# A change to a kernel

A Trainium2 kernel in raw Bass. Each change is traced through the code before it is run; then its result is given, and at the end why.

## The inputs

From the reference program:

~~~python
kernel_name = 'mk_vit_tower_d2_tok_img256_r4_1a9884'
~~~

The reference program's inputs, by name, type and shape:

~~~text
x: float32 [128, 128, 64, 3]
L0_tok_ln0_g: float32 [192]
L0_tok_ln0_b: float32 [192]
L0_tok_ln1_g: float32 [128]
L0_tok_ln1_b: float32 [128]
L0_tok_conv1_w: float32 [128, 128, 5, 3]
L0_tok_conv1_b: float32 [128]
L0_tok_conv2_w: float32 [128, 128, 5, 2]
L0_tok_conv2_b: float32 [128]
L0_tok_conv3_w: float32 [256, 128, 5, 2]
L0_tok_conv3_b: float32 [256]
L0_tok_out_w: float32 [128, 64]
L0_tok_out_b: float32 [64]
L0_attn_conv_w: float32 [64, 64, 5]
L0_attn_conv_b: float32 [64]
L0_attn_sqrt_beta: float32 [1, 1, 64]
L0_attn_ln_w: float32 [64]
L0_attn_ln_b: float32 [64]
L0_attn_q_w: float32 [64, 64]
L0_attn_q_b: float32 [64]
L0_attn_k_w: float32 [64, 64]
L0_attn_k_b: float32 [64]
L0_attn_v_w: float32 [64, 64]
L0_attn_v_b: float32 [64]
L0_attn_out_w: float32 [64, 64]
L0_attn_out_b: float32 [64]
L0_attn_gammas: float32 [8, 1, 1]
L0_ffn_router_w: float32 [8, 64]
L0_ffn_w1: float32 [8, 64, 64]
L0_ffn_b1: float32 [8, 64]
L0_ffn_w2: float32 [8, 64, 64]
L0_ffn_b2: float32 [8, 64]
L1_attn_W_Q: float32 [256, 64]
L1_attn_W_K: float32 [64, 64]
L1_attn_W_V: float32 [64, 64]
L1_attn_wq: float32 [4, 64]
L1_attn_wk: float32 [64]
L1_attn_wv: float32 [64]
L1_attn_Wg0: float32 [64, 128]
L1_attn_bg0: float32 [64]
L1_attn_Wg1: float32 [64, 128]
L1_attn_bg1: float32 [64]
L1_attn_Wout: float32 [64, 128]
L1_attn_bout: float32 [64]
L1_ffn_route_id: int32 [64]
L1_ffn_Wi: float32 [128, 64]
L1_ffn_bi: float32 [128]
L1_ffn_Wr: float32 [2, 16, 128, 128]
L1_ffn_br: float32 [2, 16, 128]
L1_ffn_Ws: float32 [2, 1, 128, 128]
L1_ffn_bs: float32 [2, 1, 128]
L1_ffn_Wo: float32 [64, 128]
L1_ffn_bo: float32 [64]
~~~

## The kernel

This version passes the check below. Parts that the changes do not touch are left out, as marked.

~~~python
from contextlib import ExitStack
import concourse.bass as bass
import numpy as np
from concourse import mybir
F32 = mybir.dt.float32
BF16 = mybir.dt.bfloat16
I32 = mybir.dt.int32
ALU = mybir.AluOpType
ACT = mybir.ActivationFunctionType
AX_X = mybir.AxisListType.X
B, T, J, D = 128, 128, 64, 64
PAIRS = B // 2
# ... lines 13 to 17 left out
NH1, C1, WIN, ROT = 4, 64, 16, 16
QB = 32
NBLK = 2 * T // QB
# ... lines 21 to 23 left out
def after(eng, sem, count):
    if isinstance(count, int) and count <= 0:
        return
    eng.wait_ge(sem, count)
def after_all(eng, carrier, *waits):
    for sem, n in waits:
        after(eng, sem, n)
    if any(not isinstance(n, int) for _, n in waits):
        carrier()
def each_pair(eng, depth, body, unroll=2):
    peel = max(unroll, -(-depth // unroll) * unroll)
    for t in range(peel):
        body(t, t % unroll, lambda d, t=t: 0 <= t - d)
    with eng.Fori(peel, PAIRS - unroll + 1, unroll) as i:
        for k in range(unroll):
            body(i + k if k else i, k, lambda d: True)
    for t in range(PAIRS, PAIRS + depth):
        body(t, t % unroll, lambda d, t=t: t - d < PAIRS)
def last(count):
    return min(count, PAIRS) if isinstance(count, int) else count
def tower(nc, a, out):
    ctx = ExitStack()
    with ctx:
        def sb(name, shape, dt=F32, c=ctx):
            return c.enter_context(nc.sbuf_tensor(name, shape, dt))
# ... lines 49 to 56 left out
        psum = ctx.enter_context(nc.psum_tensor("psum", [128, 8, 512], F32))
        h_all = sb("h_all", [128, PAIRS, 2, D])
        ident = sb("ident", [128, 128])
# ... lines 60 to 95 left out
        self.nc, self.a, self.out, self.sb, self.sem = nc, a, out, sb, sem
        self.psum, self.h_all, self.ident = psum, h_all, ident
def token_stage(st, c):
    nc, a, psum, h_all, ident = st.nc, st.a, st.psum, st.h_all, st.ident
    def sb(n, s, dt=F32):
        return st.sb(n, s, dt, c)
# ... lines 102 to 106 left out
    bias = sb("conv_bias", [128, 4])
    ln0 = sb("ln0", [128, 2, 3, J])
    ln1 = sb("ln1", [128, 2, 2, J])
# ... lines 110 to 128 left out
    stats = sb("stats_t", [128, 8, 6])
    mv = sb("mv_t", [128, 8, 2])
    lnv = sb("lnv_t", [128, 8])
    rstd = sb("rstd_t", [128, 8])
    p1, p2, p3, pT, pO = (psum[:, k] for k in range(5))
# ... lines 134 to 143 left out
    res_turned, resT_ready, projected, h_written = sem("res_turned"), sem("resT_ready"), sem("projected"), sem("h_written")
# ... lines 145 to 148 left out
    with nc.Block() as block:
        @block.sync
        def _(sp):
            for dst, src in consts:
                sp.dma_start(dst, src).then_inc(loaded, 16)
            def body(t, par, live):
                if live(0) and not (isinstance(t, int) and t >= PAIRS):
                    after(sp, scaled, t - 1)
                    sp.dma_start(xin[:, par], a["x"][bass.ds(2 * t, 2)].rearrange("g t k -> t g k")).then_inc(x_loaded[par], 16)
# ... lines 158 to 165 left out
        def _(dve):
            def carry():
# ... lines 168 to 175 left out
            def body(t, par, live):
                q = 1 - par
                last = None
                if live(0) and not (isinstance(t, int) and t >= PAIRS):
                    after(dve, x_loaded[par], (t // 2 + 1) * 16 if isinstance(t, int) else (t + (2 - par)) * 8)
                    for g in range(2):
                        last = dve.bn_stats(stats[:, g], xin[:, par, g])
                if live(2):
                    after(dve, act1, t - 1)
                    for g in range(2):
                        last = dve.bn_stats(stats[:, 2 + g], y1[:, par, :, g])
                if live(4):
                    after(dve, act2, t - 3)
                    for g in range(2):
                        last = dve.bn_stats(stats[:, 4 + g], y2[:, par, :, g])
                if live(6):
                    after(dve, act3, t - 5)
                    for g in range(2):
                        last = dve.bn_stats(stats[:, 6 + g], y3[:, par, g])
                if last is not None:
# ... lines 196 to 198 left out
                    for k in slots:
                        for g in (2 * k, 2 * k + 1):
                            last = dve.bn_aggr(mv[:, g], stats[:, g])
                    last.then_inc(var_ready, 1)
                    dve.wait_ge(var_ready, t + 1)
                    last = None
                    for k, (src, dst, gam) in enumerate(((xin[:, par].rearrange("p g (j w) -> p w g j", w=3), s0, ln0),
                                                         (y1[:, par], s1, ln0), (y2[:, par], s2, ln1))):
                        if k in slots:
                            for g in range(2):
                                last = dve.scalar_tensor_tensor(out=dst[:, :, g], in0=src[:, :, g], scalar=mv[:, 2 * k + g, 0:1],
# ... lines 210 to 220 left out
                    for k, (src, dst, gam) in enumerate(((s0, cin1, ln0), (s1, cin2, ln0), (s2, cin3, ln1))):
                        if k in slots:
                            for g in range(2):
                                last = dve.scalar_tensor_tensor(out=dst[:, par, :, g, 2:2 + J], in0=src[:, :, g], scalar=rstd[:, 2 * k + g:2 * k + g + 1],
                                                                in1=gam[:, 1], op0=ALU.mult, op1=ALU.add)
                    if 3 in slots:
                        after(dve, res_turned, t - 7)
                        for g in range(2):
                            last = dve.tensor_scalar(resn[:, par, g], y3[:, par, g].rearrange("p h j -> p (h j)"), mv[:, 6 + g, 0:1], rstd[:, 6 + g:7 + g],
# ... lines 230 to 238 left out
        def _(act):
            act.preload_act_table_set("natural_log_exp_and_others")
            act.wait_ge(loaded, 16 * len(consts))
            def body(t, par, live):
                q = 1 - par
                if live(6) if isinstance(t, int) and t >= PAIRS else True:
                    act.wait_ge(var_ready, t + 1)
                    act.activation(lnv[:], mv[:, :, 1], ACT.Ln, bias=EPS).then_inc(ln_done, 1)
                    act.wait_ge(ln_done, t + 1)
                    act.activation(rstd[:], lnv[:], ACT.Exp, scale=-0.5).then_inc(rstd_ready, 1)
                if live(1):
                    after(act, conv1_done, t)
                    after(act, normed, t - 0)
                    act.activation(y1[:, q], c1, ACT.Relu, bias=bias[:, 0:1]).then_inc(act1, 1)
                if live(3):
                    after(act, conv2_done, t - 2)
                    act.activation(y2[:, q], c2, ACT.Relu, bias=bias[:, 1:2]).then_inc(act2, 1)
                if live(7):
                    after(act, res_turned, t - 6)
                    after(act, projected, t - 8)
                    act.activation(resT[:, q].rearrange("p (s g t) -> p g s t", s=2, g=2),
                                   pT[:, 0:256].rearrange("p (g s t) -> p g s t", g=2, s=2), ACT.Copy).then_inc(resT_ready, 1)
                if live(5):
                    after(act, conv3_done, t - 4)
                    act.activation(y3[:, q, :, 0], c3[:, 0], ACT.Relu, bias=bias[:, 2:3])
                    act.activation(y3[:, q, :, 1], c3[:, 1], ACT.Relu, bias=bias[:, 3:4]).then_inc(act3, 1)
            each_pair(act, 8, body)
        @block.tensor
        def _(pe):
# ... lines 268 to 273 left out
            def body(t, par, live):
# ... lines 275 to 310 left out
def distance_attention_stage(st, c):
    nc, a, psum, h_all, ident = st.nc, st.a, st.psum, st.h_all, st.ident
    def sb(n, s, dt=F32):
        return st.sb("at_" + n, s, dt, c)
# ... lines 315 to 328 left out
    hcur = sb("hcur", [128, 2, D])
    xh = sb("xh", [128, 2, 128])
    xT = sb("xT", [65, 2, 4 + T])
    hidn = sb("hidn", [128, 2, 128])
    hT = sb("hT", [65, 2, T])
    QT = sb("QT", [128, 2, 2 * T])
    KT = sb("KT", [128, 2, 4, 2 * T])
# ... lines 336 to 346 left out
    stats, mv, lnv, rstd = sb("stats", [128, 4, 6]), sb("mv", [128, 4, 2]), sb("lnv", [128, 4]), sb("rstd", [128, 4])
    S2 = [psum[:, 3 * p:3 * p + 3].rearrange("p b n -> p (b n)") for p in range(2)]
    X, Y = psum[:, 6], psum[:, 7]
# ... lines 350 to 364 left out
    with nc.Block() as block:
# ... lines 366 to 378 left out
        def _(dve):
            def carry():
# ... lines 381 to 408 left out
            def body(t, par, live):
                p0, p1 = par % 2, 1 - par % 2
# ... lines 411 to 425 left out
                    dve.tensor_copy(hcur[:], h_all[:, bass.ds(t, 1)].rearrange("p u s d -> p (u s) d")).then_inc(s["h_copied"], 1)
# ... lines 427 to 484 left out
                if live(4):
                    after(dve, s["out_done"], t - 3)
                    hv = h_all[:, bass.ds(t - 4, 1)].rearrange("p u s d -> p (u s) d")
                    dve.tensor_tensor(hv, X[:, 0:128].rearrange("p (s d) -> p s d", s=2), hv, ALU.add).then_inc(s["h_written"], 1)
# ... lines 489 to 497 left out
        def _(act):
# ... lines 499 to 514 left out
            def body(t, par, live):
                p0, p1 = par % 2, 1 - par % 2
# ... lines 517 to 538 left out
                if live(1):
                    after(act, s["x1_ready"], t)
                    act.activation(E[:, p1], E[:, p1], ACT.Exp).then_inc(s["e1_ready"], 1)
                if live(0):
                    after(act, s["var2"], t + 1)
                    act.activation(lnv[:, 2:4], mv[:, 2:4, 1], ACT.Ln, bias=1e-12).then_inc(s["ln2"], 1)
                    after(act, s["ln2"], t + 1)
                    act.activation(rstd[:, 2:4], lnv[:, 2:4], ACT.Exp, scale=-0.5).then_inc(s["rstd2"], 1)
                if live(3):
                    turned(t, 2)
                if live(4):
                    after(act, s["a_turned"], t - 3)
                    act.activation(aT[0:64].rearrange("p s n -> p (s n)"), X[0:64, 0:256], ACT.Copy).then_inc(s["aT_ready"], 1)
                if live(3):
                    turned(t, 3)
                if live(0):
                    after(act, s["hid_turned"], t + 1)
                    act.activation(hT[0:64].rearrange("p g (s t) -> p s g t", s=2),
                                   X[0:64, 0:256].rearrange("p (s g t) -> p s g t", s=2, g=2), ACT.Copy).then_inc(s["hT_ready"], 1)
                    after(act, s["q_done"], t + 1)
                    after(act, s["s_done"], t)
                    act.activation(QT[:].rearrange("p s n -> p (s n)"), Y, ACT.Copy).then_inc(s["q_ready"], 1)
# ... lines 561 to 564 left out
                    ins.then_inc(s["k_ready"], 1)
# ... lines 566 to 568 left out
                if live(2):
                    after(act, s["x2_ready"], t - 1)
                    after(act, s["pt_turned"], (t - 2) * 4)
                    act.activation(P[:], E[:, p0], ACT.Exp).then_inc(s["p_ready"], 1)
            each_pair(act, 4, body, 4)
        @block.tensor
        def _(pe):
# ... lines 576 to 580 left out
            def turn(t, r):
                if r == 0:
                    after(pe, s["p_ready"], t - 2)
                    after(pe, s["k_ready"], last(t))
                else:
                    after(pe, s["pt_ready"], (t - 3) * 4 + r)
                for n in range(4):
                    h = 4 * (r % 2) + n
                    base = HALF * h if r < 2 else SL + T * h
                    i = pe.transpose(Y[:, 128 * n:128 * n + 128], P[:, base:base + 128], ident[:])
                i.then_inc(s["pt_turned"], 1)
            def body(t, par, live):
                p0 = par % 2
                if live(0):
# ... lines 595 to 598 left out
                    i.then_inc(s["x_turned"], 1)
# ... lines 600 to 632 left out
                if live(4):
# ... lines 634 to 637 left out
                    i.then_inc(s["out_done"], 1)
# ... lines 639 to 647 left out
                if live(3):
# ... lines 649 to 656 left out
                    i.then_inc(s["pv_done"], 1)
                if live(0):
# ... lines 659 to 669 left out
                    i.then_inc(s["s_done"], 1)
            each_pair(pe, 4, body, 4)
def mixture_stage(st, c):
    nc, a, psum, h_all, ident = st.nc, st.a, st.psum, st.h_all, st.ident
    def sb(n, s, dt=F32):
        return st.sb("moe_" + n, s, dt, c)
# ... lines 676 to 680 left out
    hcur, hnew = sb("hcur", [128, 2, D]), sb("hnew", [128, 2, D])
    tok = sb("tok", [128, 2, 128])
    tokT, xT = sb("tokT", [128, 2, 2 * T]), sb("xT", [128, 2 * T])
# ... lines 684 to 688 left out
    stats, mv, lnv, rstd = sb("stats", [128, 2, 6]), sb("mv", [128, 2, 2]), sb("lnv", [128, 2]), sb("rstd", [128, 2])
# ... lines 690 to 696 left out
    with nc.Block() as block:
# ... lines 698 to 702 left out
        def _(dve):
            def carry():
                dve.tensor_copy(scrap[:], ident[:, 0:1])
            dve.wait_ge(loaded, 16 * len(consts))
            def body(t, par, live):
                q = 1 - par
                if live(0):
                    dve.tensor_copy(hcur[:], h_all[:, bass.ds(t, 1)].rearrange("p u s d -> p (u s) d")).then_inc(s["h_copied"], 1)
# ... lines 711 to 713 left out
                    i.then_inc(s["stats1"], 1)
# ... lines 715 to 717 left out
                    i.then_inc(s["var1"], 1)
# ... lines 719 to 725 left out
                if live(0):
# ... lines 727 to 738 left out
                    i.then_inc(s["max_done"], 1)
# ... lines 740 to 743 left out
                    dve.tensor_tensor(d12[:], m8[:, :, 1], m8[:, :, 0], ALU.subtract).then_inc(s["d_done"], 1)
# ... lines 745 to 751 left out
                    dve.tensor_scalar(den[:], e12[:], 1.0, None, ALU.add).then_inc(s["den_done"], 1)
# ... lines 753 to 755 left out
                    dve.tensor_tensor(w12[:, 1], w12[:, 0], e12[:], ALU.mult).then_inc(s["w2_done"], 1)
# ... lines 757 to 762 left out
                    dve.tensor_tensor(tok[:, :, 96:96 + NEXP], eq[:, 0], eq[:, 1], ALU.add).then_inc(s["lg_ready2"], 1)
                if live(1):
                    after(dve, s["down_done"], t)
                    hv = h_all[:, bass.ds(t - 1, 1)].rearrange("p u s d -> p (u s) d")
                    dve.tensor_tensor(hv, pY[:, 0:128].rearrange("p (s d) -> p s d", s=2), hv, ALU.add).then_inc(s["h_written"], 1)
            each_pair(dve, 1, body)
        @block.scalar
        def _(act):
            act.wait_ge(loaded, 16 * len(consts))
            def body(t, par, live):
                q = 1 - par
                if live(0):
                    act.preload_act_table_set("natural_log_exp_and_others")
                    after(act, s["var1"], t + 1)
                    act.activation(lnv[:], mv[:, :, 1], ACT.Ln, bias=EPS).then_inc(s["ln1"], 1)
                    after(act, s["ln1"], t + 1)
                    act.activation(rstd[:], lnv[:], ACT.Exp, scale=-0.5).then_inc(s["rstd1"], 1)
                    after(act, s["t_turned"], t + 1)
                    act.activation(xT[:], pX[:, 0:256], ACT.Copy).then_inc(s["xT_ready"], 1)
                    after(act, s["d_done"], t + 1)
                    act.activation(e12[:], d12[:], ACT.Exp).then_inc(s["e_done"], 1)
                    after(act, s["w_turned"], t + 1)
                    act.activation(tokT[:, par], pW[:, 0:256], ACT.Copy).then_inc(s["tokT_ready"], 1)
                    after(act, s["up_done"], t + 1)
                    after(act, s["down_done"], t)
                    for k in range(2):
                        i = act.activation(G[:, 2 * k:2 * k + 2].rearrange("p e n -> p (e n)"), pH[:, k], ACT.Gelu)
                    i.then_inc(s["gelu_done"], 1)
            each_pair(act, 1, body)
        @block.tensor
        def _(pe):
            pe.wait_ge(loaded, 16 * len(consts))
            def body(t, par, live):
                q = 1 - par
                if live(0):
                    after(pe, s["t_ready"], t + 1)
                    after(pe, s["lg_ready"], t)
                    for k in range(2):
                        i = pe.transpose(pX[:, 128 * k:128 * k + 128], tok[:, k], ident[:])
                    i.then_inc(s["t_turned"], 1)
                if live(1):
                    after(pe, s["g_ready"], t)
                    after(pe, s["h_written"], t - 1)
# ... lines 806 to 811 left out
                if live(0):
                    after(pe, s["xT_ready"], t + 1)
                    for k in range(2):
                        i = pe.matmul(pX[:, 8 * k:8 * k + 8], xT[:, 128 * k:128 * k + 128], router[:], start=True, stop=True)
# ... lines 816 to 818 left out
                    for k in range(2):
                        i = pe.transpose(pW[:, 128 * k:128 * k + 128], tok[:, k], ident[:])
# ... lines 821 to 825 left out
                    i.then_inc(s["up_done"], 1)
                    for e in range(NP):
                        i = pe.matmul(pC[:, e // 2, 256 * (e % 2):256 * (e % 2) + 256], sel[:, e], tokT[:, par], start=True, stop=True)
                    i.then_inc(s["cb_done"], 1)
            each_pair(pe, 1, body)
def window_attention_stage(st, c):
    nc, a, psum, h_all, ident = st.nc, st.a, st.psum, st.h_all, st.ident
    def sb(n, s, dt=F32):
        return st.sb("wa_" + n, s, dt, c)
    def sem(n):
        return st.sem("wa_" + n)
    NG = NH1 + 2
    W = NG * C1
    PIECES = [(0, 0, 16, 0, 32), (1, 0, 0, 16, 48), (2, 0, 0, 48, 16), (2, 1, 16, 0, 32), (3, 1, 0, 16, 48)]
    wqkv, wn = sb("wqkv", [D, W]), sb("wn", [128, W])
    cosq, sinq = sb("cosq", [128, 2 * NG, 8]), sb("sinq", [128, 2 * NG, 8])
    coso, sino = sb("coso", [128, NBLK, 8]), sb("sino", [128, NBLK, 8])
    mask, identb = sb("mask", [128, NBLK * KW], BF16), sb("identb", [128, 128], BF16)
    wg, wo4 = sb("wg", [C1, NH1, 65]), sb("wo4", [64, 2, D])
# ... lines 845 to 851 stand in the diff
    mx, P0 = sb("mx", [128, NBLK]), sb("P0", [128, NBLK, KW])
    PZ, PT = sb("PZ", [128, len(PIECES), 2, 192]), sb("PT", [128, len(PIECES) * 2, 128])
    rs, os = sb("rs", [128, NBLK]), sb("os", [128, NBLK * C1 + 64])
    OT = sb("OT", [65, 2, NH1, 128])
    stats, mv, lnv, rstd = sb("stats", [128, 2, 6]), sb("mv", [128, 2, 2]), sb("lnv", [128, 2]), sb("rstd", [128, 2])
# ... lines 857 to 863 stand in the diff
    loaded, zeroed, fold, fold_mm = sem("loaded"), sem("zeroed"), sem("fold"), sem("fold_mm")
    consts = [(wqkv[:], a["w_qkv"]), (wn[:], a["w_norm"].partition_broadcast(128)), (cosq[:], a["c_cosq"]), (sinq[:], a["c_sinq"]),
              (coso[:], a["c_coso"]), (sino[:], a["c_sino"]), (sq[:, 0], a["c_maskw"]),
              (wg[:], a["w_g"]), (wo4[:], a["w_o"]), (mrow[:], a["w_bout"])]
    with nc.Block() as block:
        @block.sync
        def _(sp):
            for dst, src in consts:
                sp.dma_start(dst, src).then_inc(loaded, 16)
        @block.gpsimd
        def _(pool):
            for k, (buf, v) in enumerate(((x[:], 0.0), (qkv[:, :, :, W:W + 1], 1.0), (KT[:], 0.0), (PZ[:], 0.0), (os[:], 0.0), (OT[64:65], 1.0))):
                pool.memset(buf, v).then_inc(zeroed, 1)
                pool.wait_ge(zeroed, k + 1)
        @block.vector
        def _(dve):
            def carry():
                dve.tensor_copy(scrap[:], ident[:, 0:1])
            dve.wait_ge(loaded, 16 * len(consts))
            dve.wait_ge(zeroed, 6)
            dve.tensor_copy(mask[:], sq[:, 0]).then_inc(fold, 1)
# ... lines 885 to 971 stand in the diff
            act.wait_ge(loaded, 16 * len(consts))
# ... lines 973 to 1020 stand in the diff
            pe.wait_ge(zeroed, 6)
            for h in range(NH1):
# ... lines 1023 to 1092 stand in the diff
        return st.sb("rf_" + n, s, dt, c)
    def sem(n):
        return st.sem("rf_" + n)
    wi, ws, wo = sb("wi", [D, HID]), sb("ws", [128, 2, HID + 1]), sb("wo", [HID, D])
    bi, bo, ones = sb("bi", [HID, 1]), sb("bo", [1, D]), sb("ones", [1, 128])
    eye = sb("eye", [128, 2, HID + 1])
    ri, rf, rv, rw, rx = sb("ri", [1, PAIRS], I32), sb("rf", [1, PAIRS]), sb("rv", [1, PAIRS]), sb("rw", [1, PAIRS]), sb("rx", [1, PAIRS], I32)
    wsel, weff = sb("wsel", [128, 2, 2, HID + 1]), sb("weff", [128, 2, 2, HID + 1])
    hcur, x, xT = sb("hcur", [128, 2, D]), sb("x", [128, 2, 128]), sb("xT", [D, 2 * T])
    H1, H2, H3 = sb("H1", [HID, 2, 2 * T]), sb("H2", [HID, 2 * T]), sb("H3", [HID, 2 * T])
    fin = sb("fin", [128, 2, 2, D])
    stats, mv, lnv, rstd = sb("stats", [128, 2, 6]), sb("mv", [128, 2, 2]), sb("lnv", [128, 2]), sb("rstd", [128, 2])
    scrap = sb("scrap", [128, 1])
    pX, pA, pB, pC, pO = (psum[:, k] for k in range(5))
    names = """h_copied stats1 var1 ln1 rstd1 x_ready x_turned xT_ready in_done H1_ready l1_done H2_ready l2_done H3_ready
               out_done fin_ready weff_ready""".split()
    s = {n: sem(n) for n in names}
    loaded, zeroed, fold = sem("loaded"), sem("zeroed"), sem("fold")
    w_loaded, stored = [sem("w_loaded0"), sem("w_loaded1")], [sem("stored0"), sem("stored1")]
    consts = [(wi[:], a["r_wi"]), (ws[:], a["r_ws"]), (wo[:], a["r_wo"]), (bi[:], a["r_bi"]), (bo[:], a["r_bo"]), (eye[:], a["c_eye"]), (ri[:], a["r_route"])]
    def count16(t, par):
        return (t // 2 + 1) * 16 if isinstance(t, int) else (t + (2 - par)) * 8
    with nc.Block() as block:
        @block.sync
        def _(sp):
# ... lines 1118 to 1120 left out
            def body(t, par, live):
                q = 1 - par
                if live(0):
                    after(sp, s["weff_ready"], t - 1)
                    n = sp.value_load(rx[0:1, bass.ds(t, 1)], min_val=0, max_val=NRT)
                    sp.dma_start(wsel[:, par].rearrange("p l n -> p (l n)"), a["r_wr"][bass.ds(n, 1)].rearrange("e p n -> (e p) n")).then_inc(w_loaded[par], 16)
            each_pair(sp, 0, body)
        @block.gpsimd
        def _(pool):
# ... lines 1130 to 1133 left out
            def body(t, par, live):
                after(pool, s["fin_ready"], t + 1)
                for g in range(2):
                    pool.dma_start(out[bass.ds(2 * t + g, 1)].rearrange("b (s t) d -> t (b s) d", s=2), fin[64 * g:64 * g + 64, par]).then_inc(stored[par], 16)
            each_pair(pool, 0, body)
# ... lines 1139 to 1141 left out
        def _(dve):
            def carry():
                dve.tensor_copy(scrap[:], ident[:, 0:1])
# ... lines 1145 to 1154 left out
            link(dve.tensor_tensor(rv[:], rv[:], rw[:], ALU.mult))
            link(dve.scalar_tensor_tensor(out=rf[:], in0=rf[:], scalar=float(-NRT), in1=rv[:], op0=ALU.add, op1=ALU.mult))
            link(dve.tensor_scalar(rx[:], rf[:], float(NRT), None, ALU.add))
            link(dve.tensor_tensor(ws[:], ws[:], eye[:], ALU.add))
            def body(t, par, live):
                q = 1 - par
                if live(0):
                    after(dve, w_loaded[par], count16(t, par))
                    after(dve, s["H3_ready"], t - 1)
                    dve.tensor_tensor(weff[:, par], wsel[:, par], ws[:], ALU.add).then_inc(s["weff_ready"], 1)
                    after(dve, s["x_ready"], t)
                    dve.tensor_copy(hcur[:], h_all[:, bass.ds(t, 1)].rearrange("p u s d -> p (u s) d")).then_inc(s["h_copied"], 1)
                    after(dve, s["h_copied"], t + 1)
                    for k in range(2):
                        i = dve.bn_stats(stats[:, k], hcur[:, k])
                    i.then_inc(s["stats1"], 1)
                    after_all(dve, carry, (s["stats1"], t + 1))
                    for k in range(2):
                        i = dve.bn_aggr(mv[:, k], stats[:, k])
                    i.then_inc(s["var1"], 1)
# ... lines 1175 to 1178 left out
                    i.then_inc(s["x_ready"], 1)
                if live(2):
# ... lines 1181 to 1183 left out
                    dve.tensor_tensor(fin[:, par], pO[:, 0:128].rearrange("p (s d) -> p s d", s=2),
                                      h_all[:, bass.ds(t - 2, 1)].rearrange("p u s d -> p (u s) d"), ALU.add).then_inc(s["fin_ready"], 1)
            each_pair(dve, 2, body)
        @block.scalar
        def _(act):
            act.preload_act_table_set("natural_log_exp_and_others")
            act.wait_ge(loaded, 16 * len(consts))
            def body(t, par, live):
                q = 1 - par
                if live(0):
                    after(act, s["var1"], t + 1)
                    act.activation(lnv[:], mv[:, :, 1], ACT.Ln, bias=EPS).then_inc(s["ln1"], 1)
                    after(act, s["ln1"], t + 1)
                    act.activation(rstd[:], lnv[:], ACT.Exp, scale=-0.5).then_inc(s["rstd1"], 1)
                if live(1):
                    after(act, s["l1_done"], t)
                    act.activation(H2[:], pB[:, 0:256], ACT.Relu, bias=weff[:, q, 0, HID:HID + 1]).then_inc(s["H2_ready"], 1)
                if live(0):
                    after(act, s["x_turned"], t + 1)
                    act.activation(xT[:], pX[0:64, 0:256], ACT.Copy).then_inc(s["xT_ready"], 1)
                if live(1):
                    after(act, s["l2_done"], t)
                    after(act, s["out_done"], t - 1)
                    act.activation(H3[:], pC[:, 0:256], ACT.Relu, bias=weff[:, q, 1, HID:HID + 1]).then_inc(s["H3_ready"], 1)
                if live(0):
                    after(act, s["in_done"], t + 1)
                    act.activation(H1[:, par], pA[:, 0:256], ACT.Relu, bias=bi[:]).then_inc(s["H1_ready"], 1)
            each_pair(act, 2, body)
        @block.tensor
        def _(pe):
            pe.wait_ge(loaded, 16 * len(consts))
            pe.wait_ge(zeroed, 2)
            def body(t, par, live):
                q = 1 - par
                if live(1):
                    after(pe, s["H1_ready"], t)
                    after(pe, s["weff_ready"], t)
                    pe.matmul(pB[:, 0:256], weff[:, q, 0, 0:HID], H1[:, q], start=True, stop=True).then_inc(s["l1_done"], 1)
                if live(0):
                    after(pe, s["x_ready"], t + 1)
                    for k in range(2):
                        i = pe.transpose(pX[:, 128 * k:128 * k + 128], x[:, k], ident[:])
                    i.then_inc(s["x_turned"], 1)
                if live(1):
                    after(pe, s["H2_ready"], t)
                    pe.matmul(pC[:, 0:256], weff[:, q, 1, 0:HID], H2[:], start=True, stop=True).then_inc(s["l2_done"], 1)
                if live(0):
                    after(pe, s["xT_ready"], t + 1)
                    pe.matmul(pA[:, 0:256], wi[:], xT[:], start=True, stop=True).then_inc(s["in_done"], 1)
                if live(1):
                    after(pe, s["H3_ready"], t)
                    after(pe, s["fin_ready"], t - 1)
                    for k in range(2):
                        pe.matmul(pO[:, 64 * k:64 * k + 64], H3[:, 128 * k:128 * k + 128], wo[:], start=True, stop=False)
                        i = pe.matmul(pO[:, 64 * k:64 * k + 64], ones[:], bo[:], start=False, stop=True)
                    i.then_inc(s["out_done"], 1)
            each_pair(pe, 2, body)
def _host_constants(i):
# ... lines 1242 to 1271 left out
    both = np.concatenate([np.tile(low, (2, H0)), np.tile(high, (2, H0))], axis=1)
# ... lines 1273 to 1306 left out
    to = (p % QB)[:, None] + (64 * (n // 4) + QB * (n % 2))[None]
# ... lines 1308 to 1354 left out
~~~

## The check

Each version is built for the chip and then run in the instruction-level simulator with its race detector on. The run must end, and the outputs must be finite and agree with the reference within bounds. A version can fail by a data race, a semaphore race, a deadlock, NaN or inf, wrong values, a read of memory that it has not written, or a refusal by the build. The simulator fills memory that was never written with NaN and refuses most reads of bytes that still belong to an earlier tile. The race detector takes semaphore waits and drains, with what follows from them, as order. Queue order serves between TensorE's matmuls and transposes, except in the row-tile case below; on another engine it does not order a compute instruction's write after an earlier compute instruction's read, whatever the distance. It also counts as data races, when nothing orders them, two engines on one PSUM bank and 32-partition quadrant, reads included; two matmuls from different row tiles of one tiling mode into one bank and quadrant; and two Pool instructions in which different Q7 cores both read or both write the same 16 partitions, the cores being counted from each operand's start partition. A wait on an engine's compute instruction covers its earlier compute instructions. Most reads of SBUF or PSUM bytes last written under another tensor's name are refused, padding included.

## Change 1, to the kernel above

~~~diff
--- before.py
+++ after.py
@@ -845,7 +845,7 @@
     mrow, mw = sb("mrow", [65, NH1, D]), sb("mw", [65, NH1, D])
     hcur, x, xT = sb("hcur", [128, 2, D]), sb("x", [128, 2, 128]), sb("xT", [D, 2 * T])
     sq, ms, lnms, rn = sb("sq", [128, 2, W]), sb("ms", [128, 2 * NG]), sb("lnms", [128, 2 * NG]), sb("rn", [128, 2 * NG])
-    qkv = sb("qkv", [128, 2, 2, W + 1])
+    qkv = sb("qkv", [128, 4, 2, W + 1])
     rt = [sb(f"rt{i}", [128, 2 * NG, 8]) for i in range(4)]
     ro = [sb(f"ro{i}", [128, NBLK, 8]) for i in range(4)]
     QT, KT = sb("QT", [C1, NBLK, NH1, QB]), sb("KT", [C1, 2, WIN + T])
@@ -857,7 +857,7 @@
     scrap = sb("scrap", [128, 1])
     p0, pQ, p3, pP, pO = psum[:, 0], psum[:, 1:3], psum[:, 3], psum[:, 4:6], psum[:, 6:8]
     osb = os[:, 0:NBLK * C1].rearrange("p (n c) -> p n c", n=NBLK)
-    names = """h_copied stats1 var1 ln1 rstd1 x_ready x_turned xT_ready qkv_done sq_done ms_done lnms_done rn_done n_done w_done
+    names = """h_copied stats1 var1 ln1 rstd1 x_ready x_turned xT_ready qkv_done raw_ready sq_done ms_done lnms_done rn_done n_done w_done
                r_done rope_ready q_turned k_turned q_ready k_ready s_done max_done p0_ready pz_ready p_turned p_ready pv_done
                rs_done os_done ro_done os_ready o_turned OT_ready out_done h_written""".split()
     s = {n: sem(n) for n in names}
@@ -885,87 +885,93 @@
             dve.tensor_copy(identb[:], ident[:]).then_inc(fold, 1)
             dve.wait_ge(fold_mm, 1)
             dve.tensor_tensor(mw[:], p0[0:65, 0:256].rearrange("p (h d) -> p h d", h=NH1), mrow[:], ALU.add).then_inc(fold, 1)
-            def rotate(v, cos, sin, tmp, sign, sem_mul, sem_out, n):
+            def products(v, cos, sin, tmp):
                 x1, x2 = v[:, :, C1 - ROT:C1:2], v[:, :, C1 - ROT + 1:C1:2]
-                for o, (u, w) in zip(tmp, ((x1, cos), (x2, sin), (x1, sin), (x2, cos))):
-                    i = dve.tensor_tensor(o[:], u, w[:], ALU.mult)
-                i.then_inc(sem_mul, 1)
-                after(dve, sem_mul, n)
-                dve.tensor_tensor(x1, tmp[0][:], tmp[1][:], ALU.subtract if sign > 0 else ALU.add)
-                i = dve.tensor_tensor(x2, tmp[3][:], tmp[2][:], ALU.add if sign > 0 else ALU.subtract)
-                i.then_inc(sem_out, 1)
-            def body(t, par, live):
-                q = 1 - par
-                if live(2):
-                    after(dve, s["pv_done"], t - 1)
+                for o, (u, m) in zip(tmp, ((x1, cos), (x2, sin), (x1, sin), (x2, cos))):
+                    i = dve.tensor_tensor(o, u, m, ALU.mult)
+                return i
+            def body(t, par, live):
+                def to(d):
+                    return last(t + 1 - d if d < 1 else t - (d - 1) if d > 1 else t)
+                v = qkv[:, (par - 1) % 4]
+                if live(0):
+                    after(dve, s["x_ready"], to(1))
+                    dve.tensor_copy(hcur[:], h_all[:, bass.ds(t, 1)].rearrange("p u s d -> p (u s) d")).then_inc(s["h_copied"], 1)
+                if live(5):
+                    after(dve, s["pv_done"], to(5))
                     for k in range(2):
                         i = dve.reciprocal(rs[:, 4 * k:4 * k + 4], pO[:, k, 0:260].rearrange("p (n e) -> p n e", e=65)[:, :, 64])
                     i.then_inc(s["rs_done"], 1)
-                    after(dve, s["rs_done"], t - 1)
-                    after(dve, s["o_turned"], t - 2)
+                if live(0):
+                    after(dve, s["h_copied"], to(0))
+                    for k in range(2):
+                        i = dve.bn_stats(stats[:, k], hcur[:, k])
+                    i.then_inc(s["stats1"], 1)
+                if live(5):
+                    after(dve, s["rs_done"], to(5))
+                    after(dve, s["o_turned"], to(6))
                     for k in range(2):
                         i = dve.tensor_tensor(osb[:, 4 * k:4 * k + 4], pO[:, k, 0:260].rearrange("p (n e) -> p n e", e=65)[:, :, 0:64],
                                               rs[:, 4 * k:4 * k + 4].unsqueeze(2).to_broadcast([128, 4, C1]), ALU.mult)
                     i.then_inc(s["os_done"], 1)
-                    after(dve, s["os_done"], t - 1)
-                    rotate(osb, coso, sino, ro, -1, s["ro_done"], s["os_ready"], t - 1)
-                if live(0):
-                    dve.tensor_copy(hcur[:], h_all[:, bass.ds(t, 1)].rearrange("p u s d -> p (u s) d")).then_inc(s["h_copied"], 1)
-                    after(dve, s["h_copied"], t + 1)
-                    for k in range(2):
-                        i = dve.bn_stats(stats[:, k], hcur[:, k])
-                    i.then_inc(s["stats1"], 1)
-                    after_all(dve, carry, (s["stats1"], t + 1))
+                if live(0):
+                    after_all(dve, carry, (s["stats1"], to(0)))
                     for k in range(2):
                         i = dve.bn_aggr(mv[:, k], stats[:, k])
                     i.then_inc(s["var1"], 1)
                 if live(1):
-                    after(dve, s["s_done"], t)
+                    after(dve, s["sq_done"], to(1))
+                    dve.tensor_reduce(ms[:], sq[:].rearrange("p k (g c) -> p (k g) c", c=C1), AX_X, ALU.add).then_inc(s["ms_done"], 1)
+                if live(5):
+                    after(dve, s["os_done"], to(5))
+                    products(osb, coso[:], sino[:], [o[:] for o in ro]).then_inc(s["ro_done"], 1)
+                if live(0):
+                    after(dve, s["rstd1"], to(0))
+                    after(dve, s["x_turned"], to(1))
+                    for k in range(2):
+                        i = dve.tensor_scalar(x[:, k, 0:D], hcur[:, k], mv[:, k, 0:1], rstd[:, k:k + 1], ALU.subtract, ALU.mult)
+                    i.then_inc(s["x_ready"], 1)
+                if live(5):
+                    after(dve, s["ro_done"], to(5))
+                    dve.tensor_tensor(osb[:, :, C1 - ROT:C1:2], ro[0][:], ro[1][:], ALU.add)
+                    dve.tensor_tensor(osb[:, :, C1 - ROT + 1:C1:2], ro[3][:], ro[2][:], ALU.subtract).then_inc(s["os_ready"], 1)
+                if live(3):
+                    after(dve, s["s_done"], to(3))
                     sc = p3[:, 0:NBLK * KW].rearrange("p (n k) -> p n k", n=NBLK)
                     dve.tensor_reduce(mx[:], sc, AX_X, ALU.max).then_inc(s["max_done"], 1)
-                    after(dve, s["max_done"], t)
-                    after(dve, s["pz_ready"], t - 1)
+                if live(1):
+                    after(dve, s["rn_done"], to(1))
+                    for k in range(2):
+                        vk = v[:, k, 0:W].rearrange("p (g c) -> p g c", g=NG)
+                        i = dve.tensor_tensor(vk, vk, rn[:, NG * k:NG * k + NG].unsqueeze(2).to_broadcast([128, NG, C1]), ALU.mult)
+                    i.then_inc(s["n_done"], 1)
+                if live(3):
+                    after(dve, s["max_done"], to(3))
+                    after(dve, s["pz_ready"], to(4))
                     dve.tensor_tensor(P0[:], sc, mx[:].unsqueeze(2).to_broadcast([128, NBLK, KW]), ALU.subtract).then_inc(s["p0_ready"], 1)
-                if live(0):
-                    after(dve, s["rstd1"], t + 1)
-                    after(dve, s["x_turned"], t)
-                    for k in range(2):
-                        i = dve.tensor_scalar(x[:, k, 0:D], hcur[:, k], mv[:, k, 0:1], rstd[:, k:k + 1], ALU.subtract, ALU.mult)
-                    i.then_inc(s["x_ready"], 1)
-                    after(dve, s["sq_done"], t + 1)
-                    dve.tensor_reduce(ms[:], sq[:].rearrange("p k (g c) -> p (k g) c", c=C1), AX_X, ALU.add).then_inc(s["ms_done"], 1)
-                if live(2):
-                    after(dve, s["out_done"], t - 1)
-                    hv = h_all[:, bass.ds(t - 2, 1)].rearrange("p u s d -> p (u s) d")
-                    dve.tensor_tensor(hv, p0[:, 0:128].rearrange("p (s d) -> p s d", s=2), hv, ALU.add).then_inc(s["h_written"], 1)
-                if live(0):
-                    after(dve, s["rn_done"], t + 1)
-                    after(dve, s["pv_done"], t - 1)
-                    v = qkv[:, par]
-                    for k in range(2):
-                        i = dve.tensor_tensor(v[:, k, 0:W].rearrange("p (g c) -> p g c", g=NG), pQ[:, k, 0:W].rearrange("p (g c) -> p g c", g=NG),
-                                              rn[:, NG * k:NG * k + NG].unsqueeze(2).to_broadcast([128, NG, C1]), ALU.mult)
-                    i.then_inc(s["n_done"], 1)
-                    after(dve, s["n_done"], t + 1)
+                if live(1):
+                    after(dve, s["n_done"], to(1))
                     for k in range(2):
                         i = dve.tensor_tensor(v[:, k, 0:W], v[:, k, 0:W], wn[:], ALU.mult)
                     i.then_inc(s["w_done"], 1)
-                    after(dve, s["w_done"], t + 1)
+                    after(dve, s["w_done"], to(1))
                     for k in range(2):
                         g = slice(NG * k, NG * k + NG)
-                        vk = v[:, k, 0:W].rearrange("p (g c) -> p g c", g=NG)
-                        x1, x2 = vk[:, :, C1 - ROT:C1:2], vk[:, :, C1 - ROT + 1:C1:2]
-                        for o, (u, w) in zip(rt, ((x1, cosq), (x2, sinq), (x1, sinq), (x2, cosq))):
-                            i = dve.tensor_tensor(o[:, g], u, w[:, g], ALU.mult)
+                        i = products(v[:, k, 0:W].rearrange("p (g c) -> p g c", g=NG), cosq[:, g], sinq[:, g], [o[:, g] for o in rt])
                     i.then_inc(s["r_done"], 1)
-                    after(dve, s["r_done"], t + 1)
+                if live(6):
+                    after(dve, s["out_done"], to(6))
+                    hv = h_all[:, bass.ds(t - 6, 1)].rearrange("p u s d -> p (u s) d")
+                    dve.tensor_tensor(hv, p0[:, 0:128].rearrange("p (s d) -> p s d", s=2), hv, ALU.add).then_inc(s["h_written"], 1)
+                if live(1):
+                    after(dve, s["r_done"], to(1))
                     for k in range(2):
                         g = slice(NG * k, NG * k + NG)
                         vk = v[:, k, 0:W].rearrange("p (g c) -> p g c", g=NG)
                         dve.tensor_tensor(vk[:, :, C1 - ROT:C1:2], rt[0][:, g], rt[1][:, g], ALU.subtract)
                         i = dve.tensor_tensor(vk[:, :, C1 - ROT + 1:C1:2], rt[2][:, g], rt[3][:, g], ALU.add)
                     i.then_inc(s["rope_ready"], 1)
-            each_pair(dve, 2, body)
+            each_pair(dve, 6, body, 4)
         @block.scalar
         def _(act):
             act.preload_act_table_set("natural_log_exp_and_others")
@@ -973,48 +979,58 @@
             act.wait_ge(zeroed, 6)
             act.wait_ge(fold, 2)
             def body(t, par, live):
-                if live(0):
-                    after(act, s["var1"], t + 1)
+                def to(d):
+                    return last(t + 1 - d if d < 1 else t - (d - 1) if d > 1 else t)
+                if live(1):
+                    after(act, s["raw_ready"], to(1))
+                    after(act, s["ms_done"], to(2))
+                    act.activation(sq[:], qkv[:, (par - 1) % 4, :, 0:W], ACT.Square).then_inc(s["sq_done"], 1)
+                if live(0):
+                    after(act, s["var1"], to(0))
                     act.activation(lnv[:], mv[:, :, 1], ACT.Ln, bias=EPS).then_inc(s["ln1"], 1)
-                    after(act, s["ln1"], t + 1)
+                    after(act, s["ln1"], to(0))
                     act.activation(rstd[:], lnv[:], ACT.Exp, scale=-0.5).then_inc(s["rstd1"], 1)
-                if live(1):
-                    after(act, s["p0_ready"], t)
-                    after(act, s["p_turned"], (t - 1) * 3)
+                if live(6):
+                    after(act, s["o_turned"], to(6))
+                    after(act, s["out_done"], to(7))
+                    for k in range(2):
+                        i = act.activation(OT[0:64, k].rearrange("p h (n q) -> p n h q", n=4), pP[0:64, k].rearrange("p (n h q) -> p n h q", n=4, h=NH1), ACT.Copy)
+                    i.then_inc(s["OT_ready"], 1)
+                if live(1):
+                    after(act, s["ms_done"], to(1))
+                    act.activation(lnms[:], ms[:], ACT.Ln, bias=1e-8, scale=1.0 / C1).then_inc(s["lnms_done"], 1)
+                if live(0):
+                    after(act, s["x_turned"], to(0))
+                    act.activation(xT[:], p0[0:64, 0:256], ACT.Copy).then_inc(s["xT_ready"], 1)
+                if live(1):
+                    after(act, s["lnms_done"], to(1))
+                    act.activation(rn[:], lnms[:], ACT.Exp, scale=-0.5).then_inc(s["rn_done"], 1)
+                if live(2):
+                    after(act, s["q_turned"], to(2))
+                    after(act, s["s_done"], to(3))
+                    for k in range(2):
+                        i = act.activation(QT[:, 4 * k:4 * k + 4].rearrange("p n h q -> p h n q"), pQ[0:64, k].rearrange("p (h n q) -> p h n q", h=NH1, n=4), ACT.Copy)
+                    i.then_inc(s["q_ready"], 1)
+                    after(act, s["k_turned"], to(2))
+                    act.activation(KT[:, :, WIN:].rearrange("p g (k t) -> p k g t", k=2), p0[0:64, 0:256].rearrange("p (k g t) -> p k g t", k=2, g=2), ACT.Copy)\
+                       .then_inc(s["k_ready"], 1)
+                if live(4):
+                    for r in range(3):
+                        after(act, s["p_turned"], (t - 4) * 3 + r + 1)
+                        n = 4 if r < 2 else 2
+                        act.activation(PT[:, 4 * r:4 * r + n].rearrange("p m n -> p (m n)"), pP[:, r % 2, 0:128 * n], ACT.Copy).then_inc(s["p_ready"], 1)
+                if live(3):
+                    after(act, s["p0_ready"], to(3))
+                    after(act, s["p_turned"], (t - 3) * 3)
                     for n, (kind, _, w0, k0, w) in enumerate(PIECES):
                         b = 4 * (kind // 2) + kind % 2
                         i = act.activation(PZ[:, n, :, k0:k0 + w], P0[:, b:b + 3:2, w0:w0 + w], ACT.Exp, scale=C1 ** -0.5)
                     i.then_inc(s["pz_ready"], 1)
                 if live(0):
-                    after(act, s["x_turned"], t + 1)
-                    act.activation(xT[:], p0[0:64, 0:256], ACT.Copy).then_inc(s["xT_ready"], 1)
-                if live(2):
-                    after(act, s["o_turned"], t - 1)
-                    for k in range(2):
-                        i = act.activation(OT[0:64, k].rearrange("p h (n q) -> p n h q", n=4), pP[0:64, k].rearrange("p (n h q) -> p n h q", n=4, h=NH1), ACT.Copy)
-                    i.then_inc(s["OT_ready"], 1)
-                if live(0):
-                    after(act, s["qkv_done"], t + 1)
-                    for k in range(2):
-                        i = act.activation(sq[:, k], pQ[:, k, 0:W], ACT.Square)
-                    i.then_inc(s["sq_done"], 1)
-                    after(act, s["ms_done"], t + 1)
-                    act.activation(lnms[:], ms[:], ACT.Ln, bias=1e-8, scale=1.0 / C1).then_inc(s["lnms_done"], 1)
-                    after(act, s["lnms_done"], t + 1)
-                    act.activation(rn[:], lnms[:], ACT.Exp, scale=-0.5).then_inc(s["rn_done"], 1)
-                    after(act, s["q_turned"], t + 1)
-                    for k in range(2):
-                        i = act.activation(QT[:, 4 * k:4 * k + 4].rearrange("p n h q -> p h n q"), pQ[0:64, k].rearrange("p (h n q) -> p h n q", h=NH1, n=4), ACT.Copy)
-                    i.then_inc(s["q_ready"], 1)
-                    after(act, s["k_turned"], t + 1)
-                    act.activation(KT[:, :, WIN:].rearrange("p g (k t) -> p k g t", k=2), p3[0:64, 0:256].rearrange("p (k g t) -> p k g t", k=2, g=2), ACT.Copy)\
-                       .then_inc(s["k_ready"], 1)
-                if live(1):
-                    for r in range(3):
-                        after(act, s["p_turned"], (t - 1) * 3 + r + 1)
-                        w = 4 if r < 2 else 2
-                        act.activation(PT[:, 4 * r:4 * r + w].rearrange("p m n -> p (m n)"), pP[:, r % 2, 0:128 * w], ACT.Copy).then_inc(s["p_ready"], 1)
-            each_pair(act, 2, body)
+                    after(act, s["qkv_done"], to(0))
+                    after(act, s["pv_done"], to(4))
+                    act.activation(qkv[:, par, :, 0:W], pQ[:, :, 0:W], ACT.Copy).then_inc(s["raw_ready"], 1)
+            each_pair(act, 6, body, 4)
         @block.tensor
         def _(pe):
             pe.wait_ge(loaded, 16 * len(consts))
@@ -1023,70 +1039,79 @@
                 i = pe.matmul(p0[0:65, 64 * h:64 * h + 64], wg[:, h], wo4[:, h // 2], start=True, stop=True)
             i.then_inc(fold_mm, 1)
             pe.wait_ge(fold, 3)
-            def body(t, par, live):
-                q = 1 - par
-                if live(1):
-                    after(pe, s["q_ready"], t)
-                    after(pe, s["k_ready"], t)
+            def turn(t, rounds):
+                for r in rounds:
+                    for m in range(4 * r, min(4 * r + 4, 10)):
+                        i = pe.transpose(pP[:, r % 2, 128 * (m % 4):128 * (m % 4) + 128], PZ[:, m // 2].rearrange("p g n -> p (g n)")[:, 128 * (m % 2):128 * (m % 2) + 128], ident[:])
+                    i.then_inc(s["p_turned"], 1)
+            def body(t, par, live):
+                def to(d):
+                    return last(t + 1 - d if d < 1 else t - (d - 1) if d > 1 else t)
+                if live(6):
+                    after(pe, s["os_ready"], to(6))
+                    after(pe, s["p_ready"], 3 * to(5))
+                    for n in range(NBLK):
+                        i = pe.transpose(pP[:, n // 4, 128 * (n % 4):128 * (n % 4) + 128], os[:, C1 * n:C1 * n + 128], ident[:])
+                    i.then_inc(s["o_turned"], 1)
+                if live(3):
+                    after(pe, s["k_ready"], to(3))
+                    after(pe, s["p0_ready"], to(4))
                     pe.matmul(p3[:, 0:NBLK * KW], identb[:], mask[:], start=True, stop=False, skip_group_check=True)
                     for n in range(NBLK):
                         k, g, b = n // 4, n // 2 % 2, n % 2
                         i = pe.matmul(p3[:, KW * n:KW * n + KW], QT[:, n].rearrange("p h q -> p (h q)"), KT[:, g, 64 * k + 32 * b:64 * k + 32 * b + KW],
                                       start=False, stop=True, skip_group_check=True)
                     i.then_inc(s["s_done"], 1)
-                if live(0):
-                    after(pe, s["x_ready"], t + 1)
-                    after(pe, s["h_written"], t - 2)
+                if live(2):
+                    after(pe, s["rope_ready"], to(2))
+                    after(pe, s["raw_ready"], to(1))
+                    for k in range(2):
+                        for h in range(NH1):
+                            i = pe.transpose(pQ[:, k, 128 * h:128 * h + 128], qkv[:, (par - 2) % 4, k, 64 * h:64 * h + 128], ident[:])
+                    i.then_inc(s["q_turned"], 1)
+                if live(0):
+                    after(pe, s["x_ready"], to(0))
+                    after(pe, s["h_written"], to(7))
                     for k in range(2):
                         i = pe.transpose(p0[:, 128 * k:128 * k + 128], x[:, k], ident[:])
                     i.then_inc(s["x_turned"], 1)
+                if live(4):
+                    after(pe, s["pz_ready"], to(4))
+                    after(pe, s["OT_ready"], to(6))
+                    turn(t, (0, 1))
                 if live(2):
-                    after(pe, s["os_ready"], t - 1)
-                    after(pe, s["p_ready"], (t - 2) * 3 + 3)
-                    for n in range(NBLK):
-                        i = pe.transpose(pP[:, n // 4, 128 * (n % 4):128 * (n % 4) + 128], os[:, C1 * n:C1 * n + 128], ident[:])
-                    i.then_inc(s["o_turned"], 1)
-                if live(0):
-                    after(pe, s["xT_ready"], t + 1)
-                    after(pe, s["q_ready"], t)
+                    after(pe, s["xT_ready"], to(0))
+                    for k in range(2):
+                        i = pe.transpose(p0[:, 128 * k:128 * k + 128], qkv[:, (par - 2) % 4, k, 256:384], ident[:])
+                    i.then_inc(s["k_turned"], 1)
+                if live(0):
+                    after(pe, s["xT_ready"], to(0))
+                    after(pe, s["q_ready"], to(2))
                     for k in range(2):
                         i = pe.matmul(pQ[:, k, 0:W], xT[:, 128 * k:128 * k + 128], wqkv[:], start=True, stop=True)
                     i.then_inc(s["qkv_done"], 1)
-                if live(2):
-                    after(pe, s["OT_ready"], t - 1)
+                if live(4):
+                    after(pe, s["p_ready"], (t - 4) * 3 + 1)
+                    turn(t, (2,))
+                if live(6):
+                    after(pe, s["OT_ready"], to(6))
+                    after(pe, s["k_ready"], to(2))
+                    after(pe, s["h_written"], to(7))
                     for k in range(2):
                         for h in range(NH1):
                             i = pe.matmul(p0[:, 64 * k:64 * k + 64], OT[:, k, h], mw[:, h], start=h == 0, stop=h == NH1 - 1)
                     i.then_inc(s["out_done"], 1)
-                if live(0):
-                    after(pe, s["rope_ready"], t + 1)
-                    for k in range(2):
-                        for h in range(NH1):
-                            i = pe.transpose(pQ[:, k, 128 * h:128 * h + 128], qkv[:, par, k, 64 * h:64 * h + 128], ident[:])
-                    i.then_inc(s["q_turned"], 1)
-                    after(pe, s["p0_ready"], t)
-                    for k in range(2):
-                        i = pe.transpose(p3[:, 128 * k:128 * k + 128], qkv[:, par, k, 256:384], ident[:])
-                    i.then_inc(s["k_turned"], 1)
-                if live(1):
-                    after(pe, s["pz_ready"], t)
-                    if live(2):
-                        after(pe, s["OT_ready"], t - 1)
-                    for r in range(3):
-                        if r == 2:
-                            after(pe, s["p_ready"], (t - 1) * 3 + 1)
-                        for m in range(4 * r, min(4 * r + 4, 10)):
-                            i = pe.transpose(pP[:, r % 2, 128 * (m % 4):128 * (m % 4) + 128], PZ[:, m // 2].rearrange("p g n -> p (g n)")[:, 128 * (m % 2):128 * (m % 2) + 128], ident[:])
-                        i.then_inc(s["p_turned"], 1)
-                    after(pe, s["p_ready"], (t - 1) * 3 + 3)
+                if live(4):
+                    after(pe, s["p_ready"], (t - 4) * 3 + 3)
+                    after(pe, s["os_done"], to(5))
                     for n in range(NBLK):
                         kind, g = 2 * (n // 4) + n % 2, n // 2 % 2
                         mine = [(m, p[1]) for m, p in enumerate(PIECES) if p[0] == kind]
                         for j, (m, k) in enumerate(mine):
-                            i = pe.matmul(pO[:, n // 4, 65 * (n % 4):65 * (n % 4) + 65], PT[:, 2 * m + g], qkv[:, q, k, 320:385],
+                            i = pe.matmul(pO[:, n // 4, 65 * (n % 4):65 * (n % 4) + 65], PT[:, 2 * m + g], qkv[:, par, k, 320:385],
                                           start=j == 0, stop=j == len(mine) - 1)
                     i.then_inc(s["pv_done"], 1)
-            each_pair(pe, 2, body)
+            each_pair(pe, 6, body, 4)
 def routed_stage(st, c):
     nc, a, psum, h_all, ident, out = st.nc, st.a, st.psum, st.h_all, st.ident, st.out
     def sb(n, s, dt=F32):
~~~

### Trace

1. Hunks in order.
- `qkv` grows from two to four slots.
- Semaphore `raw_ready` is added.
- DVE body: depth 6, unroll 4, helper `to(d)`, `v = qkv[:, (par - 1) % 4]`; it uses hcur, stats, mv, x, ms, rn, osb, rs, P0 and mx, and banks 0, 3, 6 and 7.
- ACT body: depth 6, unroll 4; copies pQ raw into `qkv[:, par]`, squares from SBUF, moves the k evacuation from p3 to p0.
- PE body: depth 6, unroll 4; k transposes go to p0, PV runs at stage 4, out at stage 6.

2. Loop and helper. `peel = max(4, ceil(6/4)*4) = 8`. The Fori covers t=8..60 in fours (stop 64-4+1=61), and the tail is t=64..69. In the peel `par = t % 4`, and in the loop par = k with i a multiple of 4, so slots agree. PAIRS is 64. `to(0)=t+1`, `to(1)=t`, and `to(d)=t-d+1` for d>1. So `to(d)` is the count after pair t-d is done. For an integer it is capped at 64; for a register it is at most 63+1. In the tail, live(0) requires `t - 0 < 64`, which is false, and live(6) holds through t=69. Does `last` inside DVE's body get shadowed? The new body has no assignment to `last`, so it resolves to the module function.

3. The uncapped forms: `(t - 4) * 3 + r + 1` sits under live(4), so t-4<64. `(t - 3) * 3` sits under live(3). Both are in range. `3 * to(5)` equals 3*(t-4), all p_ready through pair t-5.

4. Space: qkv adds 2*2*385*4 = 6160 bytes per partition. The total cannot be formed from the printed lines, as lines of the attention stages are left out; the wa stage itself is all printed. Its large parts: wqkv and wn 1536 each, sq 3072, qkv 12320, P0 8*KW*4, PZ 5*2*192*4=7680, PT 10*512=5120, QT 8*4*32*4=4096, OT 4096; h_all is 64*2*64*4=32768. That is far below 208 KiB.

5. Qkv slots. ACT at t writes slot t%4 (pair t). At t, DVE's live(1) and ACT's Square use (t-1)%4, pair t-1. PE's transposes use (t-2)%4, pair t-2. PV uses `qkv[:, par, k, 320:385]` at stage 4: pair t-4, slot t%4. That slot is also the one pair t's raw copy writes. ACT waits `pv_done` to(4) = t-3, meaning pairs 0..t-4 done. That closes the overwrite. The pair t-4 transposes precede PV on PE's queue, so the same wait covers them. DVE's uses of that slot are covered through rope_ready, then q_turned, then PE.

6. Cycle question from that: ACT at its end of iteration t waits PV of pair t-4, which is the last block of PE's iteration t. PE's PV waits `p_ready` (t-4)*3+3, issued by ACT earlier in iteration t, and os_done to(5), DVE iteration t. PE's out block at t waits OT_ready to(6), from ACT iteration t, early. DVE's live(5) waits pv_done to(5), of PE iteration t-1. So raw_ready for t is the last event of iteration t, and none of iteration t needs it: Square waits raw_ready to(1).

7. Orders in one iteration, mid t=20. PE: (a) o_turn 14 needs os_ready count 15 (pair 14; DVE live(5) at t=19) and p_ready 48 (pair 15, ACT at t=19). (b) Scores 17 need k_ready 18 (ACT at t=19) and p0_ready 17. (c) q_turn 18 needs rope_ready 19 (DVE at t=19, pair 18) and raw_ready 20 (pair 19, ACT at t=19 end). (d) x turn 20 needs x_ready 21 and h_written 14. DVE reaches x_ready at t=20 after pv_done 16 (PE t=19), os_done's o_turned 15 (pair 14, step a), sq_done 20 (ACT first), ro, and rstd1 21.
ACT: Square needs raw_ready and ms_done 19; then Ln waits var1 21; DVE var1 comes after os_done, so after (a), fine. ACT OT needs o_turned 15 and out_done 14. Next ms_done 20, DVE after sq_done. Then x_turned 21: PE (d), needing x_ready from DVE, whose waits are rstd1 (done). Then rn_done. q_turned 19 is (c), s_done 18 is (b). k_turned 19 is after turns 0 and 1 of pair 16 on PE: pz_ready 17 (ACT t=19) and OT_ready 15 (ACT earlier), then `xT_ready` 21 (ACT earlier). All resolve.

8. Continuing: PE qkv matmul waits xT_ready 21 and q_ready 19; ACT does q_ready then waits k_turned, which PE emits earlier. ACT then does p_turned rounds for pair 16: round 0 and 1 already issued; round 2 needs p_turned 51, PE turn(2) after p_ready 49. PE's qkv matmul before that needs only xT_ready and q_ready. Fine. Then ACT waits p0_ready 18 for pair 17: DVE max waits s_done 18, then rn_done 20 (ACT earlier), then P0 waits `pz_ready` to(4)=17 (pair 16). Fine. ACT's p_turned 51 already met. Then qkv_done 21, pv_done 17: PE out block waits OT_ready 15, k_ready 19, h_written to(7)=14 (pair 13, DVE t=19); PV waits os_done 16, pair 15, DVE at t=20. No cycle. DVE h_written at t=20 waits out_done 15, PE same iteration, no later DVE need for it.

9. PSUM bank 0. Users in order: x turn 20 (writes), ACT xT copy, k turn 18, ACT KT copy, out 14, DVE residual. x turn waits h_written to(7)=14 (pair 13), the last reader; k turn waits xT_ready; out waits k_ready. At t=64.. with live(0) off: k turn 62 at t=64 waits xT_ready capped 64, already past; the earlier user of bank 0 is out 57 at t=63, read by DVE residual 57. Does k turn 62 wait on that read? The h_written wait stands in the live(0) block, which is dead at t=64. What else? q_turn 62 waits rope_ready to(2)=63 (pair 62).

10. When does DVE emit rope_ready count 63? Pair 62 is DVE t=63. In DVE's order at t=63, the residual (`live(6)`) writes h_written for pair 57 before the last rope block. So rope_ready 63 comes after the residual 57 in DVE's queue, and a wait on a compute instruction covers its engine's earlier compute ones. PE's q_turn at t=64 waits it, before the k turn. That closes t=64. At t=65: k turn 63 follows out 58 at t=64 and DVE residual 58 at t=64. q_turn 63 waits rope_ready 64, from DVE t=64, live(1), whose rope block follows residual 58. This closes as well. From t=66 there are no k turns; out 60 at t=66 waits h_written to(7)=60-... 66-6=60, pairs 0..59, right.
In the peel, t=2: k turn 0 follows x turn 2, with xT_ready 3. Good. t=6: out 0 after k_ready 5 (pair 4), good; t=7 x turn needs h_written to(7)=1, pair 0. Good.

11. Banks 1-2 (pQ): q_turn 18, ACT QT copy, qkv matmul 20, ACT raw copy 20, q_turn 19 at t=21 after raw_ready 21. qkv matmul waits q_ready to(2). In t=0,1: qkv 0; at t=1 qkv 1 waits q_ready to(2)=0, skipped! Raw copy 0 is read by ACT at the end of t=0. Matmul 1 writes pQ at t=1. What orders it? It waits xT_ready to(0)=2: ACT's xT copy at t=1, which follows raw copy 0 in ACT's queue; a wait on a compute instruction covers its engine's earlier compute ones. Closed. At t=64, q_turn 62 waits raw_ready to(1)=64, good; t=65: q_turn 63 after QT copy of 62 at t=64. Its wait raw_ready is capped at 64. Does anything earlier in PE at t=65 wait? Scores 62 wait `k_ready` to(3)=63, pair 62, and ACT's k copy follows its QT copy. Closed.

12. Bank 3: scores 17 wait p0_ready to(4)=17 (pair 16); DVE reads it by max and P0. QT and KT: QT copy waits s_done to(3); KT copy follows in ACT, so it is covered. Scores read KT and QT through k_ready. Good.
Banks 4-5 (pP): o_turn 14 waits p_ready of pair 15; turns 0 and 1 of 16 wait OT_ready 15; turn 2 writes bank 4 after round 0's p_ready 49. At t=4,5, OT_ready to(6) is 0 or negative, skipped: turn of pair 1 at t=5 overwrites after pair 0's PT copies at t=4; PE's PV at t=4 waited p_ready 3. Closed. At t=68+, turn stops at t=67.
Banks 6-7: PV 16 waits os_done 16 (pair 15), whose reads of pO include rs. Good.

13. SBUF hazards. PT: ACT writes pair 16 after PV 15; p_turned 49 follows PV on PE's queue, so it covers. PZ: pair 17's exp waits p_turned 51. P0: waits pz_ready. os: written after o_turned 15; rope writes on os after ro_done. ro: rewritten by products at t=21; its readers made os_ready at t=20. DVE same-engine write after read: at t=21 DVE waited o_turned 15 (pair 15-1), PE o_turn 14... count to(6)=16 at t=21, pair 15, which waited os_ready 16. Covers.
rs: reciprocal at t=21 rewrites after os_done 16's reads; PV 16 waited os_done 16, and pv_done 17 is awaited. Good. OT: ACT waits out_done to(7). hcur: waits x_ready. x: waits x_turned to(1). stats at t=21 vs bn_aggr at t=20: x_ready 21 follows bn_aggr on DVE. mv: bn_aggr at 21 vs tensor_scalar and ACT Ln: x_ready 21 covers DVE; rstd1 21 covers ACT.

14. ms: the reduce at t=21 vs ACT's Ln of ms at t=20: sq_done 21 is later in ACT's queue. sq: Square waits ms_done to(2). lnms: Exp(t=20) vs Ln(t=21): the Ln waits ms_done 21, whose reduce waits on sq_done 21, after that Exp in ACT's queue. lnv: the Ln at t=21 waits var1 22, after DVE waited rstd1 21. rstd: ACT writes at 21 after var1 22, after x's tensor_scalar. rn: ACT Exp at t=21 vs DVE scaling at t=20: ms_done 21 follows it. mx and rt: max at t=21 rewrites mx read by the P0 subtract at t=20; s_done 19's scores waited p0_ready to(4)=18 (pair 17). rt: products at t=21 vs the rope reads at t=20: a wait that carries rope_ready 20 back would order them. x_ready? DVE waits s_done 19 at t=21; PE's scores 18 precede q_turn 19, so that does not. x_turned to(0) is awaited by ACT before rn_done: PE's x turn 21 follows q_turn 19, which waited rope_ready 20. ACT's rn Exp at t=21 follows `x_turned` to(0), and DVE waited rn_done 21. That closes; at t=64 live(0) is off on ACT.

15. At t=64 on DVE, live(1), pair 63, rt is rewritten. Readers are the rope tensor_tensors of t=63 (rope_ready 63). DVE's waits in t=64 before the products: pv_done 60, rs_done, o_turned 59, os_done, sq_done 64, ro_done, s_done 62, rn_done 64, max_done 62, pz_ready 61, n_done, w_done. Does any DVE completion wait cover an earlier one? n_done 64 is incremented by a DVE instruction issued after the t=63 rope writes, and a wait on an engine's compute instruction covers its earlier compute instructions. So waiting rs_done or n_done covers the rope reads anyway. This also covers v, whose in-place writes each await the former stage.

16. In-register-loop waits on one semaphore after another with no carrier: only stats1 uses `after_all`, as in the passing code. Several waits before one instruction are common there too. bn_stats after h_copied at live(0): the reciprocals lie between, and the wait stands. `var1` is fine. Stats1's aggregation waits to(0). The bn_stats of hcur needs h_copied to(0): yes.

17. First reads. qkv column W (384) in all four slots is set to 1.0 by the memset over `qkv[:, :, :, W:W + 1]`, and PE waits zeroed 6. The k turn reads 256:384; q reads up to 64*3+128=320. Columns 320:385 at `k` feed PV: v plus ones. wn multiplies v as well, as before. KT's first 16 columns are zeroed. `products` with `cosq[:, g]` is shaped [128, 6, 8], matching x1. osb with `coso[:]` is [128, 8, 8]. Signs: x2 of os = ro[3]-ro[2], x1 = ro[0]+ro[1], as for sign -1 before.

18. Values: rn scaling is now in place on raw SBUF; Square reads `qkv[..., 0:W]` before the scaling, ordered by sq_done through rn_done. h_all: pair t-6 is updated in place, pair t read at t: disjoint. ACT's 3-D pQ read `pQ[:, :, 0:W]` spans two banks; both were written by one qkv_done group. Fp32 operands are legal. The os padding: the os tail of 64 is memset. Accumulation: out's `start=h==0` per k in one bank, groups run in sequence.

19. The riskiest access is the k turn into bank 0 in the tail, where the h_written wait is absent; q_turn's `after(pe, s["rope_ready"], to(2))`, emitted after the residual on DVE, closes it. The second is the reuse of a qkv slot, closed by `after(act, s["pv_done"], to(4))`. No fault was found. The forecast is a pass, with some doubt left for the many transitive orders.

Verdict before the run: it passes the check (chance of passing: 83 in 100).

### Result

The version passed the check.

## Why change 1 passed

A near version failed with a data race:

~~~text
PsumBankConflict: PSUM bank conflict (core 0): PE WRITE(psum) and the earlier DVE READ(psum) both use PSUM bank 0, partitions 0-31, and nothing orders them: the earlier instruction is DVE instruction #8596 and engine PE is only synchronized with DVE instructions through #8595.
Prior Instruction I-4732 : DVE TensorTensor wait:S[wa_out_done]>=60 out=[dt.float32@h_all_set+7552:[[8192, 128], [1, 128]]] in=[dt.float32@psum_set:[[4096, 128], [1, 128]], dt.float32@h_all_set+7552:[[8192, 128], [1, 128]]] op=AluOpType.add  update:S[wa_h_written]++1
[cut]
~~~

From that version to this one:

~~~diff
--- before.py
+++ after.py
@@ -1082,5 +1082,4 @@
                 if live(2):
                     after(pe, s["xT_ready"], to(0))
-                    after(pe, s["h_written"], to(7))
                     for k in range(2):
                         i = pe.transpose(p0[:, 128 * k:128 * k + 128], qkv[:, (par - 2) % 4, k, 256:384], ident[:])
@@ -1098,4 +1097,5 @@
                     after(pe, s["OT_ready"], to(6))
                     after(pe, s["k_ready"], to(2))
+                    after(pe, s["h_written"], to(7))
                     for k in range(2):
                         for h in range(NH1):
~~~

Bank 0 in the tail is the tightest place. Past the last pair the `live(0)` block, with its `h_written` wait, is off; from t=66 the `live(2)` block is off too (66-2=64). PE still runs `out` for pair 60 at t=66, writing `p0`, which DVE's residual for pair 59 read at t=65.

The line that holds it is `after(pe, s["h_written"], to(7))` in the `live(6)` block: to(7)=60, so pairs 0 to 59 are read.

In the near version that line stood in the `live(2)` block, so at t=66 no PE wait covered that read. The message fits: the read waits `S[wa_out_done]>=60` and touches `h_all_set+7552`, and 7552/128=59. It does not name the PE write; likely it is the first `out` matmul of pair 60. PE's scores at t=66 wait `p0_ready` 63, the DVE write just before residual 59, which is likely #8595; the residual is #8596.

The deciding rule is the check's, and the Trainium skill's PSUM page agrees: two engines must not use one bank and quadrant unordered, reads included.

Dropping the wait from the k turn is safe: at t=64 and 65 `rope_ready` 63 and 64 come after residuals 57 and 58 on DVE.

The trace in hindsight. Step 10 decided it: "out 60 at t=66 waits h_written to(7)=60" is exactly the wait the near version lacks there. Its two k-turn cases recount correctly as well: rope_ready 63 at t=64 and 64 at t=65, each emitted by DVE one iteration earlier (t=63 and t=64), after the residual of that earlier iteration. Step 19 ranked the k turn as riskiest; the near run failed later, likely at `out`, which step 10 had already closed.

A slip in step 3: `3 * to(5)` is capped by `last`, so at t=69 it is 3*64=192 and not 3*(t-4)=195, which would never be reached. The pass settles the closing doubt about "the many transitive orders" for the simulator: rt reuse, pQ at t=1 and t=65, and the qkv slots raised no race. The chip is not run.

To carry over. When a software pipeline is deepened, take each tail trip with its dead `live` blocks removed, and check that every remaining PSUM write still has, in its own block or through another live wait, an order after the bank's last reader on another engine.
